# A change to a kernel

A Trainium2 kernel in raw Bass. Each change is traced through the code before it is run; then its result is given, and at the end why.

## The inputs

From the reference program:

~~~python
kernel_name = 'mk_gps_d2_gnn_r32_6c3144'
~~~

The reference program's inputs, by name, type and shape:

~~~text
x: float32 [3125, 256]
src: int32 [50000]
dst: int32 [50000]
edge_weight: float32 [50000]
L0_gnn_Ws: float32 [4, 256, 64]
L0_gnn_bs: float32 [4, 64]
L0_gnn_aw: float32 [4, 129]
L0_gnn_ab: float32 [4]
L0_mix_W_qkv: float32 [256, 768]
L0_mix_b_qkv: float32 [768]
L0_mix_W_out: float32 [256, 256]
L0_mix_b_out: float32 [256]
L0_ffn_gate_w: float32 [256, 16]
L0_ffn_gate_b: float32 [16]
L0_ffn_w1: float32 [16, 256, 512]
L0_ffn_b1: float32 [16, 512]
L0_ffn_w2: float32 [16, 512, 256]
L0_ffn_b2: float32 [16, 256]
L0_ffn_gamma: float32 [256]
L0_ffn_beta: float32 [256]
L1_gnn_W: float32 [256, 256]
L1_gnn_att_src: float32 [4, 64]
L1_gnn_att_dst: float32 [4, 64]
L1_gnn_bias: float32 [256]
L1_mix_w_norm1: float32 [256]
L1_mix_w_qkv: float32 [256, 768]
L1_mix_w_out: float32 [256, 256]
L1_mix_b_out: float32 [256]
L1_mix_w_norm2: float32 [256]
L1_ffn_Wr: float32 [256, 8]
L1_ffn_br: float32 [8]
L1_ffn_W1: float32 [8, 256, 512]
L1_ffn_b1: float32 [8, 512]
L1_ffn_W2: float32 [8, 512, 256]
L1_ffn_b2: float32 [8, 256]
L1_ffn_gamma: float32 [256]
L1_ffn_beta: float32 [256]
~~~

## The kernel

This version passes the check below. Parts that the changes do not touch are left out, as marked.

~~~python
from contextlib import ExitStack
import concourse.bass as bass
from concourse import mybir
F32 = mybir.dt.float32
I32 = mybir.dt.int32
U32 = mybir.dt.uint32
BF16 = mybir.dt.bfloat16
ALU = mybir.AluOpType
ACT = mybir.ActivationFunctionType
AX = mybir.AxisListType.X
P = 128
NN = 3125
NP = 125
TN = 25
D = 256
DC = D // P
H = 4
HD = D // H
# ... lines 19 to 30 left out
G1_BINS = -(-NN // B1)
G1_N = (NE + G1_BINS * (P - 1)) // P
G1_N += -G1_N % 8
W1 = HD + 1
ROW1 = H * W1 + H
TB = 5
NB = TN // TB
# ... lines 38 to 62 left out
class Order:
    def __init__(self, eng, sem):
        self.eng, self.sem, self.n, self.off = eng, sem, 0, None
# ... lines 66 to 71 left out
    def settle(self):
        self.eng.wait_ge(self.sem, self.value())
    def settle_alone(self):
        wait_alone(self.eng, self.sem, self.value())
# ... lines 76 to 80 left out
def wait_alone(eng, sem, value):
    eng.wait_ge(sem, value)
    if not isinstance(value, int):
        eng.nop(nofuse=True)
# ... lines 85 to 114 left out
def group_bins(o, bin_of, column, reached, ps_column, ps_row, iota_groups, nbins, ngroups, s_col, s_row, done):
    o.eng.sem_inc(s_col, 1)
# ... lines 117 to 123 left out
def turn_starts(nc, pe, start, ps_column, ps_row, reached, ident, one, nbins, ngroups, s_col, s_row, done):
    pe.wait_ge(s_col, 2 * done + 1)
    n = start.shape[0]
    nc.tensor.transpose(ps_column[0:nbins, 0:n], start[:, 0:nbins], ident[0:n, 0:n]).then_inc(s_row, 1)
    pe.wait_ge(s_col, 2 * done + 2)
    nc.tensor.matmul(ps_row[0:1, 0:ngroups], one[0:nbins, 0:1], reached[0:nbins, 0:ngroups], start=True, stop=True).then_inc(s_row, 1)
# ... lines 130 to 165 left out
def keep_transposed(act, sem, xT, ps):
    flat = xT.rearrange("p t c n -> p (t c n)")
    act.activation(flat[:, 0:4 * DC * NP].rearrange("p (b n) -> p b n", b=2), ps[:, 0:2, 0:2 * DC * NP], ACT.Copy)
    act.activation(flat[:, 4 * DC * NP:], ps[:, 2, 0:DC * NP], ACT.Copy).then_inc(sem, 1)
# ... lines 170 to 175 left out
        for at, sem, value in stops:
# ... lines 177 to 202 left out
def scatters_landed(pool, s_scat, count):
    for half in range(2):
        pool.wait_ge(s_scat[half], 16 * sum(t // RUN % 2 == half for t in range(count)))
class Memory:
# ... lines 207 to 214 left out
    def ps(self, name, shape, dt=F32):
        bank = self.ctx.enter_context(self.nc.psum_tensor(f"{self.stage}_{name}", [P, 512], dt))
        size = 1
        for n in shape[1:]:
            size *= n
        flat = bank[0:shape[0], 0:size]
        return flat if len(shape) == 2 else flat.rearrange("p (a b) -> p a b", a=shape[1])
    def banks(self, name, n, dt=F32):
        return self.ctx.enter_context(self.nc.psum_tensor(f"{self.stage}_{name}", [P, n, 512], dt))
    def sem(self, name):
        self.sems.append(self.nc.alloc_semaphore(f"{self.stage}_{name}"))
        return self.sems[-1]
def stage_project0(nc, a, k):
    with ExitStack() as ctx:
# ... lines 229 to 272 left out
        wout = m.sb("wout", [P, DC, D])
        bout = m.sb("bout", [NP, D])
# ... lines 275 to 347 left out
        s_mix = m.sem("mixed")
# ... lines 349 to 353 left out
        def _(sp):
# ... lines 355 to 371 left out
            sp.dma_start(bout[:], a["L0_mix_b_out"].partition_broadcast(NP)).then_inc(s_w, 16)
# ... lines 373 to 381 left out
            sp.sem_inc(s_tab, 16)
# ... lines 383 to 389 left out
        def _(pool):
# ... lines 391 to 398 left out
            nc.gpsimd.memset(k["ident"][:], 0.0).then_inc(s_const, 1)
            nc.gpsimd.memset(k["before"][:], 1.0).then_inc(s_const, 1)
            nc.gpsimd.memset(k["one"][:], 1.0).then_inc(s_const, 1)
# ... lines 402 to 417 left out
        def _(act):
# ... lines 419 to 421 left out
            def keep_xT(t):
                wait_alone(act, s_xT, t + 1)
                nc.scalar.activation(xT[:], ps_T[:, 0:DC, 0:NP], ACT.Copy).then_inc(s_xTs, 1)
            def step(t, last):
# ... lines 426 to 429 left out
                for j in range(2):
                    nc.scalar.activation(qkc[:, j, :], qk[:, j, :], ACT.Copy, accum_out=sums[:, j:j + 1]).then_inc(s_sum, 1)
# ... lines 432 to 436 left out
                act.sem_inc(s_sq, 1)
# ... lines 438 to 444 left out
            act.sem_inc(s_sq, 1)
# ... lines 446 to 450 left out
            nc.scalar.activation(kvT[:].rearrange("p a d -> p (a d)"), ps_T[:].rearrange("p a d -> p (a d)"), ACT.Copy).then_inc(s_kvTs, 1)
            act.wait_ge(s_kw, 1)
            nc.scalar.activation(kw[:], ps_mix[:], ACT.Copy).then_inc(s_kws, 1)
            def keep_qvT(t):
                act.wait_ge(s_qvT, t + 1)
                act.wait_ge(s_mix, max(t, 1))
                nc.scalar.activation(qvT[:, t % 2], turned[t % 2][:, :, 0:NP], ACT.Copy).then_inc(s_qvTs, 1)
# ... lines 458 to 460 left out
        def _(dve):
# ... lines 462 to 488 left out
            dve.sem_inc(s_cnt, 1)
# ... lines 490 to 545 left out
            dve.sem_inc(s_var, 1)
            for b in range(0, TN * R1, RB):
                rank_count_bins(o, bin_of1[:], cnt, mask, k["iota"], b, RB)
                dve.sem_inc(s_tally, 1)
            o.settle()
            dve.sem_inc(s_cnt, 1)
# ... lines 552 to 638 left out
            dve.sem_inc(s_mixd, 1)
            def mix(t, b):
                xt = row_of(k["x"], t)
                wait_alone(dve, s_mix, t + 2)
# ... lines 643 to 650 left out
        def _(pe):
            mm = nc.tensor.matmul
# ... lines 653 to 655 left out
            mm(ps_rank[:, 1, 0:G0_BINS], k["one"][:], cnt[:, 0:G0_BINS], start=True, stop=True).then_inc(s_base, 1)
# ... lines 657 to 664 left out
                    last = nc.tensor.transpose(ps_T[:, c, 0:NP], xn[:, c * P:(c + 1) * P], k["ident"][0:NP, 0:NP])
# ... lines 666 to 684 left out
            pe.sem_inc(s_kv, 1)
            pe.wait_ge(s_cnt, 2)
            mm(ps_rank[:, 0, :], k["before"][:], cnt[:], start=True, stop=True)
            mm(ps_rank[:, 1, :], k["one"][:], cnt[:], start=True, stop=True).then_inc(s_base, 1)
# ... lines 689 to 705 left out
                    last = nc.tensor.transpose(pT[:, b, c * P:(c + 1) * P], kv[:, c, b * P:(b + 1) * P], k["ident"][:])
# ... lines 707 to 713 left out
            pe.sem_inc(s_mix, 1)
# ... lines 715 to 719 left out
                        last = nc.tensor.transpose(turned[t % 2][:, j * DC + c, 0:NP], rows[:, t, c * P:(c + 1) * P], k["ident"][0:NP, 0:NP])
                last.then_inc(s_qvT, 1)
            def mix(t):
# ... lines 723 to 728 left out
                last.then_inc(s_mix, 1)
# ... lines 730 to 736 left out
def stage_edges0(nc, a, k):
    with ExitStack() as ctx:
# ... lines 739 to 787 left out
        s_sc = m.sem("scores")
# ... lines 789 to 807 left out
        def _(sp):
# ... lines 809 to 817 left out
        def _(pool):
# ... lines 819 to 838 left out
        def _(dve):
# ... lines 840 to 845 left out
            def scores(s, q, i):
# ... lines 847 to 853 left out
                nc.vector.tensor_tensor(sc, sc, rows[:, q * 2:q * 2 + 2, D:], ALU.add).then_inc(s_sc, 1)
# ... lines 855 to 880 left out
            v.tensor_copy(identb[:], k["ident"][:]).then_inc(s_pick, 1)
# ... lines 882 to 907 left out
            dve.sem_inc(s_srck, 1)
            peeled = o.n
            def step(s, q, i):
# ... lines 911 to 917 left out
                if not over:
# ... lines 919 to 921 left out
                    if first and s == AHEAD:
# ... lines 923 to 926 left out
                        dve.sem_inc(s_digits, 1)
# ... lines 928 to 935 left out
        def _(act):
            def evacuate(s, q):
                act.wait_ge(s_T, s + 1)
                nc.scalar.activation(hotT[:, q % 2], ps_T[q % 2][0:NP, :, 0:P], ACT.Copy).then_inc(s_Tk, 1)
            def keep(s, q):
                block_of = act.value_load(k["bin0"][0:1, bass.ds(s, 1)], min_val=0, max_val=G0_BINS - 1)
# ... lines 942 to 945 left out
            def step(s, q, i):
                if i is not None:
                    act.wait_ge(s_sc, s + 1)
# ... lines 949 to 962 left out
            nc.scalar.activation(turned[:], ps_A[0:G0_BINS, 1, 0:H * NP].rearrange("p (h n) -> p h n", h=H), ACT.Copy).then_inc(s_turnk, 1)
            act.wait_ge(s_const, 2 + H)
            act.sem_inc(s_keep, RING)
# ... lines 966 to 969 left out
        def _(pe):
            def transpose(s, q):
                pe.wait_ge(s_hot, s + 1)
                for j in range(2):
                    halves = hot[:, q * 2 + j, :].bitcast(BF16).rearrange("p (n b) -> p n b", b=2)
                    last = nc.tensor.transpose(ps_T[q % 2][0:NP, j, 0:P], halves[:, :, 1], identb[:])
                last.then_inc(s_T, 1)
# ... lines 977 to 1010 left out
            nc.tensor.matmul(ps_A[:, 0, 0:GROUPS], k["one"][0:1, :], bins[:], start=True, stop=True).then_inc(s_bin, 1)
# ... lines 1012 to 1026 left out
def stage_gate(nc, a, k):
    with ExitStack() as ctx:
# ... lines 1029 to 1052 left out
        earlier = m.sb("earlier", [NP, E0])
# ... lines 1054 to 1082 left out
        def _(sp):
# ... lines 1084 to 1087 left out
        def _(act):
# ... lines 1089 to 1097 left out
            nc.scalar.activation(k["b1T"][:], ps_b[:, 0:E0 * F0 // P], ACT.Copy).then_inc(s_bk, 1)
# ... lines 1099 to 1108 left out
        def _(dve):
# ... lines 1110 to 1118 left out
            def measure(u):
# ... lines 1120 to 1124 left out
                dve.sem_inc(s_var, 1)
# ... lines 1126 to 1131 left out
            def keep_logits(u):
# ... lines 1133 to 1137 left out
                dve.sem_inc(s_Lk, 1)
# ... lines 1139 to 1183 left out
            dve.sem_inc(s_cnt, 1)
            o.done(v.tensor_tensor_scan(earlier[:], k["one"][0:NP, 0:E0], cnt[:], 0.0, ALU.mult, ALU.add))
# ... lines 1186 to 1210 left out
        def _(pe):
            pe.wait_ge(s_w, 16 * 3)
            nc.tensor.transpose(ps_b[:, 0:E0 * F0 // P], b1r[:], k["ident"][0:E0 * F0 // P, 0:E0 * F0 // P]).then_inc(s_b, 1)
# ... lines 1214 to 1219 left out
                        last = nc.tensor.transpose(place[:, c, :], rows[:, u * TB + j, c * P:(c + 1) * P], k["ident"][0:NP, 0:NP])
# ... lines 1221 to 1237 left out
            nc.tensor.matmul(ps_rank[0:NP, 0, :], k["before"][0:NP, 0:NP], cnt[:], start=True, stop=True)
            nc.tensor.matmul(ps_rank[0:NP, 1, :], k["one"][0:NP, 0:NP], cnt[:], start=True, stop=True).then_inc(s_base, 1)
            turn_starts(nc, pe, start, ps_T[:, 0], ps_T[:, 1], reached, k["ident"], k["one"], E0, X_N + 2, s_col, s_row, 0)
def stage_experts(nc, a, k):
    with ExitStack() as ctx:
# ... lines 1243 to 1282 left out
        s_h = m.sem("hidden_made")
# ... lines 1284 to 1288 left out
        def turns(eng, step, count=X_N):
# ... lines 1290 to 1303 left out
        def _(pool):
# ... lines 1305 to 1316 left out
        def _(sp):
# ... lines 1318 to 1353 left out
        def _(act):
            def keep_x(s, q):
                act.wait_ge(s_xT, s + 1)
                nc.scalar.activation(xT[:, q % 2], ps_x[q % 2][:], ACT.Copy).then_inc(s_xTk, 1)
            def copy_w1(s):
                e = expert(act, s)
                if after(s, 1):
                    wait_alone(act, s_h, s)
                else:
                    act.wait_ge(s_col, PLANE)
                nc.scalar.activation(w1[:].rearrange("p c f -> p (c f)"), k["w1"][:, bass.ds(e, 1), :, :].rearrange("p a c f -> p (a c f)"),
                                     ACT.Copy).then_inc(s_w1, 1)
# ... lines 1366 to 1382 left out
        def _(dve):
# ... lines 1384 to 1389 left out
            dve.sem_inc(s_digits, 1)
# ... lines 1391 to 1408 left out
            def keep_h(s, q):
                e = expert(dve, s)
                wait_alone(dve, s_h, s + 1)
# ... lines 1412 to 1429 left out
        def _(pe):
# ... lines 1431 to 1433 left out
                    last = nc.tensor.transpose(ps_x[q % 2][:, c, :], xs[:, q, c * P:(c + 1) * P], k["ident"][:])
                last.then_inc(s_xT, 1)
            def first_product(s, q):
# ... lines 1437 to 1442 left out
                last.then_inc(s_h, 1)
# ... lines 1444 to 1471 left out
def stage_project1(nc, a, k):
    with ExitStack() as ctx:
# ... lines 1474 to 1477 left out
        w, qT, kvz, rms, x, rows = k["w_p1"], k["qT"], k["kvz"], k["rms"], k["x"], k["normed"]
# ... lines 1479 to 1481 left out
        att = m.sb("att", [P, 2, D])
# ... lines 1483 to 1497 left out
        lin = m.sb("lin", [NP, TB, H * W1])
# ... lines 1499 to 1510 left out
        ps_T = m.banks("ps_T", 3)
        ps_p = m.banks("ps_p", 2)
        ps_v = m.banks("ps_v", 2)
        ps_kv = m.ps("ps_kv", [P, DC * (P + 1)])
# ... lines 1515 to 1527 left out
        s_q = m.sem("q_made")
# ... lines 1529 to 1542 left out
        s_sc = m.sem("score_rows")
# ... lines 1544 to 1552 left out
        def _(sp):
            for j, name in enumerate(("L1_gnn_att_src", "L1_gnn_att_dst")):
                sp.dma_start(att[:, j, :], a[name].rearrange("h o -> (h o)").partition_broadcast(P)).then_inc(s_w, 16)
# ... lines 1556 to 1565 left out
            extra = B1 * G1_BINS - NN
            sp.dma_start(k["table1"][NN:B1 * G1_BINS, :], zrow[0:extra, :]).then_inc(s_zero, 16)
            sp.dma_start(k["score1"][NN:, :], zrow[0:extra, 0:2 * H]).then_inc(s_zero, 16)
            sp.dma_start(k["table1"][B1 * G1_BINS:, :], zrow[:]).then_inc(s_zero, 16)
            to = k["table1"][0:NN, :].rearrange("(p t) d -> p t d", p=NP)
            for t in range(TN):
                sp.wait_ge(s_vxk, t + 1)
                sp.dma_start(to[:, t, 0:H * W1], lin[:, t % TB, :]).then_inc(s_tab, 16)
            sp.wait_ge(s_sc, 1)
            for rows_ in (slice(0, EVEN), slice(EVEN, NP)):
                sp.dma_start(to[rows_, :, H * W1:], score[rows_, :, 0:H]).then_inc(s_zero, 16)
# ... lines 1577 to 1583 left out
        def _(pool):
# ... lines 1585 to 1605 left out
        def _(act):
# ... lines 1607 to 1612 left out
            def normalise(u):
                act.wait_ge(s_back, u + 1)
                for j, t in enumerate(columns(u)):
                    last = nc.scalar.activation(rows[:, t, :], x[:, t, :], ACT.Identity, scale=unroots[:, u, 1, j:j + 1], bias=back[:, t:t + 1])
                last.then_inc(s_xn, 1)
            def keep_tile(t, j):
                act.wait_ge(s_vx, t + 1)
                nc.scalar.activation(lin[:, j, :].rearrange("p (h c) -> p h c", h=H)[:, :, 0:HD],
                                     ps_v[0:NP, t % 2, 0:D].rearrange("p (h c) -> p h c", h=H), ACT.Copy, scale=rms[:, t:t + 1])
                nc.scalar.activation(score[:, t, :], ps_v[0:NP, t % 2, D:D + 2 * H], ACT.Copy, scale=rms[:, t:t + 1]).then_inc(s_vxk, 1)
                act.wait_ge(s_low, t + 1)
                nc.scalar.activation(low[:, j, :], low[:, j, :], ACT.Exp)
                nc.scalar.activation(val[:, j, :, 0:P], ps_p[0:NP, t % 2, D:].rearrange("p (c n) -> p c n", c=DC), ACT.Copy).then_inc(s_exp, 1)
            def project(u):
# ... lines 1627 to 1633 left out
                for j, t in enumerate(columns(u)):
# ... lines 1635 to 1644 left out
            for c in range(DC):
                last = nc.scalar.activation(w[:, c, 0:3 * D], w[:, c, 0:3 * D], ACT.Copy, scale=n1[:, c:c + 1])
# ... lines 1647 to 1653 left out
        def _(dve):
# ... lines 1655 to 1714 left out
            def project(u):
# ... lines 1716 to 1721 left out
                dve.wait_ge(s_q, n)
# ... lines 1723 to 1760 left out
            def clear(n):
                size = G1_BINS * (W1 + 1) // 3
# ... lines 1763 to 1767 left out
            for c in range(DC):
                for j in range(2):
                    o.settle()
                    o.done(v.tensor_tensor(wprod[:], w[:, c, 3 * D:4 * D], att[:, j, :], ALU.mult))
# ... lines 1772 to 1774 left out
            dve.sem_inc(s_wa, 1)
# ... lines 1776 to 1805 left out
            dve.sem_inc(s_sc, 1)
# ... lines 1807 to 1809 left out
            for c in range(DC):
                o.done(v.tensor_tensor(kvz[:, c, 0:P], kvs_of[c][:, 0:P], same[:], ALU.mult))
                o.done(v.tensor_scalar(kvz[:, c, P:], heads, kvs_of[c][:, P:], None, ALU.mult))
# ... lines 1813 to 1820 left out
        def _(pe):
            mm = nc.tensor.matmul
# ... lines 1823 to 1825 left out
            mm(ps_kv, zrow[:, 0:P], w[:, 0, 0:DC * (P + 1)], start=True, stop=False, skip_group_check=True)
            def state(t):
                pe.wait_ge(s_k, t + 1)
                for c in range(DC):
                    last = mm(kvs_of[c], key[:, t % TB, c * P:(c + 1) * P], val[:, t % TB, c, :], start=False, stop=False, skip_group_check=True)
                last.then_inc(s_kv, 1)
            def turn(u):
# ... lines 1833 to 1835 left out
                for j, place in enumerate(tile_places(ps_T)):
                    for c in range(DC):
                        last = nc.tensor.transpose(place[:, c, :], rows[:, u * TB + j, c * P:(c + 1) * P], k["ident"][0:NP, 0:NP])
                last.then_inc(s_xT, 1)
            def queries(u):
                pe.wait_ge(s_xTk, u + 1)
                for part, t0, n, bank, at in PIECES:
                    for c in range(DC):
                        last = mm(ps_T[:, bank, at:at + n * NP].rearrange("p (t n) -> p t n", t=n), w[:, c, part * P:(part + 1) * P],
                                  xT[:, t0:t0 + n, c, :], start=c == 0, stop=c == DC - 1)
                last.then_inc(s_q, 1)
            for u in range(NB):
# ... lines 1848 to 1851 left out
                for j, t in enumerate(columns(u)):
                    if t >= 2:
                        pe.wait_ge(s_k, t - 1)
                    for c in range(DC):
                        last = mm(ps_p[0:NP, t % 2, :], xT[:, j, c, :], w[:, c, D:3 * D], start=c == 0, stop=c == DC - 1)
# ... lines 1857 to 1859 left out
                    for c in range(DC):
                        last = mm(ps_v[0:NP, t % 2, 0:D + 2 * H], xT[:, j, c, :], w[:, c, 3 * D:], start=c == 0, stop=c == DC - 1)
# ... lines 1862 to 1865 left out
            mm(ps_kv, zrow[:, 0:P], w[:, 0, 0:DC * (P + 1)], start=False, stop=True, skip_group_check=True).then_inc(s_kv, 1)
            pe.wait_ge(s_l, 1)
            nc.tensor.transpose(ps_T[0:H, 0, 0:NP], least[:], k["ident"][0:NP, 0:NP]).then_inc(s_lT, 1)
            pe.wait_ge(s_l, 2)
            mm(ps_T[:, 1, 0:H], leastb[:], k["ident"][0:H, 0:H], start=True, stop=True).then_inc(s_lT, 1)
def stage_edges1(nc, a, k):
    with ExitStack() as ctx:
        m = Memory(nc, ctx, "e1")
        TG = 8
# ... lines 1875 to 1878 left out
        SPLIT = 3
        HALF = TG // 2
        PARTS = [slice(0, G1_BINS // 2), slice(G1_BINS // 2, G1_BINS)]
        MIXED = (TN - 1) // 2
        wout, bout, n2, normed, kvz = k["wout_p1"], k["bout_p1"], k["n2"], k["normed"], k["kvz"]
        spare = k["record1"].rearrange("p e f -> p (e f)")
        att = spare[0:NP, 0:D]
        attT = spare[:, D:D + DC * NP].rearrange("p (c n) -> p c n", c=DC)
# ... lines 1887 to 1893 left out
        nodes = m.sb("nodes", [P, G1_BINS, 2 * H])
        to = m.sb("to", [P, G1_BINS])
        own = m.sb("own", [P, G1_BINS])
        ownrow = k["q_room"][:, 0:G1_BINS * W1].rearrange("p (k w) -> p k w", k=G1_BINS)
        acc = k["sums1"].rearrange("p (b w) -> p b w", b=G1_BINS)
        at = G1_BINS * (W1 + 1)
        state = k["room"][:, at:at + RING * TG * (W1 + 1)].rearrange("p (j q w) -> p j q w", j=RING, q=TG)
        at += RING * TG * (W1 + 1)
# ... lines 1902 to 1905 left out
        turned = m.sb("turned", [G1_BINS, 2, P])
        left = m.sb("left", [P, G1_N])
        pick = left[0:G1_BINS]
# ... lines 1909 to 1920 left out
        scale = m.sb("scale", [P, RING, TG])
        tos3 = m.sb("tos3", [P, SPLIT, G1_N], BF16)
        z3 = m.sb("z3", [P, SPLIT, TG], BF16)
        spreads = m.sb("spreads", [P, TG, 2, SPLIT, H], BF16)
        found = m.sb("found", [P, 2 * TG, H])
        score = m.sb("score", [P, TG, H])
        ex = m.sb("ex", [P, TG, H])
        zend = m.sb("zend", [P, 2, G1_BINS])
# ... lines 1929 to 1939 stand in the diff
        s_binT = m.sem("block_scores_turned")
        s_binTk = m.sem("block_scores_turned_kept")
        s_bin = m.sem("blocks_spread")
        s_pick = m.sem("picks_ready")
        s_tos = m.sem("tile_scores")
        s_rows = [m.sem(f"rows{j}") for j in range(RING)]
        s_hot = m.sem("one_hot")
        s_hot4 = m.sem("one_hot_over_heads")
        s_hT = m.sem("one_hot_T")
        s_hTk = m.sem("one_hot_T_kept")
# ... lines 1950 to 1953 left out
        s_sc = m.sem("scores")
        s_ex = m.sem("exponentials")
        s_wt = m.sem("weights")
        s_scale = m.sem("scales")
        s_agg = m.sem("added_up")
        s_acc = m.sem("accumulated")
        s_keep = m.sem("sums_kept")
        s_end = m.sem("own_differences")
        s_oe = m.sem("own_exponentials")
# ... lines 1963 to 1969 stand in the diff
        s_att = m.sem("mix_rows")
        s_attT = m.sem("mix_rows_turned")
        s_attTk = m.sem("mix_rows_turned_kept")
        s_mix = m.sem("mix_outputs")
        s_h = m.sem("mix_added")
        s_x = m.sem("x_added")
        s_sq = m.sem("mix_squares")
        s_var = m.sem("mix_variance")
# ... lines 1978 to 1995 left out
        def known(i):
            return isinstance(i, int)
        def mixing(i, j, u, odd, even):
            if not known(i):
                (odd if j % 2 == 0 else even)(u * 2 + j // 2)
            elif i % 2:
                odd((i - 1) // 2)
            else:
                even((i - 2) // 2)
        def a_tile(t):
            return not known(t) or 0 <= t < TN
        def row_of(t3, t):
            return t3[:, bass.ds(t, 1), :].rearrange("p a d -> p (a d)")
        def sums_of(j):
            return ps_A2[:, j % 2 * 2:j % 2 * 2 + 2]
# ... lines 2011 to 2013 left out
        def _(sp):
            by_lane = k["score1"].rearrange("(n k) c -> n (k c)", n=B1)
            rows_of = k["table1"][0:B1 * G1_BINS, :].rearrange("(n k) d -> n k d", n=B1)
# ... lines 2017 to 2019 left out
            sp.wait_ge(s_num, TN)
            for h in range(H):
                sp.dma_start(ownrow[h * B1:(h + 1) * B1], rows_of[:, :, h * W1:(h + 1) * W1]).then_inc(s_own, 16)
            for n, part in enumerate(PARTS):
# ... lines 2024 to 2028 left out
        def _(pool):
# ... lines 2030 to 2045 left out
        def _(dve):
# ... lines 2047 to 2055 left out
            def mark(i, j, u):
                dve.wait_ge(s_rows[j], 128 * (u + 1 + (j == RING - 1)))
                dve.wait_ge(s_hot, i + 1)
                v.tensor_tensor(by_head(marked[:]), over_heads(j), spread(rows[:, j, :, H * W1:].unsqueeze(3), P, TG, H, B1),
                                ALU.mult).then_inc(s_mk, 1)
            def scores(i, j):
                sc = score[:]
                wait_alone(dve, s_S, i + 1)
                o.done(v.tensor_reduce(found[:], ps_S.rearrange("p x (c h) -> p x h c", c=SPLIT), AX, ALU.add))
                to_and_top = found[:].rearrange("p (t a) h -> p t a h", a=2)
                o.settle()
                o.done(v.tensor_tensor(sc, rows[:, j, :, H * W1:], to_and_top[:, :, 0], ALU.add))
# ... lines 2068 to 2070 left out
                v.tensor_tensor(sc, sc, to_and_top[:, :, 1], ALU.subtract).then_inc(s_sc, 1)
            def ready_to_add(i, j):
                wait_alone(dve, s_scale, i + 1)
                if not (known(i) and i < RING):
                    wait_alone(dve, s_keep, (i - RING + 1) * TG)
                v.tensor_copy(state[:, j, :, W1], tiles_of(tops, i, 1))
                wait_alone(dve, s_agg, i + 1)
            def add_tile(i, j, q):
                before = state[:, j, q - 1, 0:W1] if q else state[:, (j - 1) % RING, TG - 1, 0:W1]
                if not (known(i) and i == 0 and q == 0):
                    dve.wait_ge(s_acc, i * TG + q)
                v.scalar_tensor_tensor(state[:, j, q, 0:W1], before, scale[:, j, q:q + 1], sums_of(j)[:, q // HALF, q % HALF * W1:(q % HALF + 1) * W1],
# ... lines 2083 to 2087 left out
            def in_head_column(out, parts):
                shape = [P, TG, SPLIT, H]
                return v.tensor_tensor(out, spread(parts.rearrange("p c t -> p t c").unsqueeze(3), *shape),
                                       spread(headsel[:].unsqueeze(1).unsqueeze(1), *shape), ALU.mult)
            def raise_tops(i, add):
                to_i = tiles_of(tos, i)
                o.done(in_head_column(spreads[:, :, 0], tos3[:, :, bass.ds(i * TG, TG)]))
                wait_alone(dve, s_mT, i + 1)
                o.done(v.tensor_reduce(most[:].rearrange("p (b t) -> p b t", b=2),
                                       ps_mT[:].rearrange("p b (t e) -> p b t e", t=HALF), AX, ALU.max))
                add(0)
# ... lines 2099 to 2106 stand in the diff
                o.done(v.tensor_tensor(z[:, 0, :], tiles_of(tops, i), to_i, ALU.add))
                o.done(v.tensor_tensor(z[:, 1, :], tiles_of(tops, i, 1), to_i, ALU.add))
                add(3)
                o.settle()
                o.done(v.scalar_tensor_tensor(z[:], z[:], 0.2, z[:], ALU.mult, ALU.max))
                add(4)
                o.settle()
                o.done(v.tensor_copy(z3[:, 0], z[:, 1, :]))
# ... lines 2115 to 2120 left out
                o.settle_alone()
# ... lines 2122 to 2127 left out
                o.settle_alone()
                dve.sem_inc(s_spr, 1)
# ... lines 2130 to 2141 left out
            o.done(v.tensor_copy(bins[:], k["bin1"][:]))
# ... lines 2143 to 2145 left out
            v.tensor_copy(identb[:], k["ident"][:]).then_inc(s_const, 1)
# ... lines 2147 to 2152 left out
            v.tensor_copy(acc[:, :, W1], own[:]).then_inc(s_const, 1)
            dve.wait_ge(s_bin, 1)
            spread_bins = ps_mT[:, 0, 0:G1_N]
            v.tensor_scalar(pick[:], spread_bins[0:G1_BINS], k["number"][0:G1_BINS, :], None, ALU.is_equal).then_inc(s_pick, 1)
# ... lines 2157 to 2162 left out
            o.done(v.tensor_copy(tos[:], ps_A2[:, 0, 0:G1_N]))
            o.done(v.tensor_copy(owns[:], ps_A2[:, 1, 0:G1_N]))
# ... lines 2165 to 2174 left out
            def divide(t):
                wait_alone(dve, s_num, t + 1)
                v.tensor_scalar(z8[:], ps_num[:, :, P:], 1e-6, None, ALU.add).then_inc(s_den, 1)
# ... lines 2178 to 2181 left out
                v.tensor_tensor(att.rearrange("p (c h n) -> p c h n", c=DC, h=4), ps_num[:, :, 0:P].rearrange("p c (h n) -> p c h n", h=4),
                                spread(z8[:].unsqueeze(3), *parts), ALU.mult).then_inc(s_att, 1)
            def add_mix(t):
                wait_alone(dve, s_mix, t + 1)
                v.scalar_tensor_tensor(row_of(normed, t), row_of(normed, t), rms[:, bass.ds(t, 1)], ps_out, ALU.mult, ALU.add).then_inc(s_h, 1)
                wait_alone(dve, s_h, t + 1)
                v.tensor_tensor(row_of(k["x"], t), row_of(k["x"], t), row_of(normed, t), ALU.add).then_inc(s_x, 1)
            def add_gbias(u):
                if u == 0:
                    dve.wait_ge(s_x, TN)
# ... lines 2192 to 2202 stand in the diff
                adds = not (known(i) and i < 2)
                def add(q):
                    if adds:
                        add_tile(i - 2, two_before, q)
                if not over:
                    mark(i, j, u)
                if not (known(i) and (i < 1 or i > TURNS)):
                    scores(i - 1, before)
                if not over:
                    one_hot(i + 1, (j + 1) % RING)
                if not (known(i) and (i < 1 or i > TURNS)):
# ... lines 2214 to 2216 left out
                if not over:
                    raise_tops(i, add)
                    mixing(i, j, u, odd, even)
                    if known(i) and GBIAS_FROM <= i < GBIAS_FROM + NB:
# ... lines 2221 to 2230 left out
            o.done(v.tensor_tensor(zend[:, 1, :], acc[:, :, W1], to[:], ALU.add))
# ... lines 2232 to 2237 left out
            for part in PARTS:
                own_part, sums = ownrow[:, part, :], acc[:, part, 0:W1]
                w = acc[:, part, HD:W1]
                n = part.stop - part.start
                o.done(v.tensor_tensor(own_part, own_part, spread(own[:, part].unsqueeze(2), P, n, W1), ALU.mult))
# ... lines 2243 to 2254 left out
            dve.wait_ge(s_x, TN)
            for t in range(TN):
                o.done(v.scalar_tensor_tensor(normed[:, t, :], normed[:, t, :], rs[:, t:t + 1], n2, ALU.mult, ALU.mult))
            o.settle()
            o.done(v.tensor_tensor(k["x"][:], k["x"][:], normed, ALU.add))
        @block.scalar
        def _(act):
            def keep_hot(i, j):
# ... lines 2263 to 2271 stand in the diff
                                         ACT.Copy).then_inc(s_keep, 1)
            def over_heads(i, q):
                wait_alone(act, s_hot, i + 1)
                nc.scalar.activation(hot4[:, q % 2].rearrange("p t (h n) -> p t h n", h=H), spread(hot[:, q].unsqueeze(2), P, TG, H, B1),
                                     ACT.Copy).then_inc(s_hot4, 1)
            def stage_q(t):
                if not (known(t) and t == 0):
# ... lines 2279 to 2299 stand in the diff
                if u is not None:
                    over_heads(i + 1, (j + 1) % RING)
                if not (known(i) and i < 3):
                    keep_sums(i - 3, (j - 3) % RING)
                if u is not None:
                    mixing(i, j, u, odd, even)
                    keep_hot(i + 1, (j + 1) % RING)
# ... lines 2307 to 2309 left out
            nc.scalar.activation(turned[:], ps_mT[0:G1_BINS, 1, 0:2 * P].rearrange("p (a b) -> p a b", a=2), ACT.Copy).then_inc(s_binTk, 1)
# ... lines 2311 to 2319 left out
        def _(pe):
            mm = nc.tensor.matmul
            def turn_hot(i, j):
                wait_alone(pe, s_hot4, i + 1)
                if not (known(i) and i == 0):
                    wait_alone(pe, s_hTk, i)
# ... lines 2326 to 2328 left out
            def turn_marked(i):
                wait_alone(pe, s_mk, i + 1)
                for q in range(TG):
                    last = nc.tensor.transpose(ps_mT[:, q // HALF, q % HALF * P:(q % HALF + 1) * P], marked[:, q, :], k["ident"][:])
                last.then_inc(s_mT, 1)
            def add_up(i, j):
                wait_alone(pe, s_wt, i + 1)
                for q in range(TG):
                    at = q % HALF * W1
                    for h in range(H):
                        last = mm(sums_of(j)[h * B1:(h + 1) * B1, q // HALF, at:at + W1], weight[:, q, h * B1:(h + 1) * B1],
                                  rows[:, j, q, h * W1:(h + 1) * W1], start=True, stop=True)
                last.then_inc(s_agg, 1)
            def spread_to_edges(i, j):
                wait_alone(pe, s_spr, i + 1)
                wait_alone(pe, s_hTk, i + 1)
                for q in range(TG):
                    last = mm(ps_S[:, 2 * q:2 * q + 2, :].rearrange("p a x -> p (a x)"), hotT[:, j % 2, q, :], spreads[:, q].rearrange("p a c h -> p (a c h)"),
                              start=True, stop=True)
                last.then_inc(s_S, 1)
# ... lines 2349 to 2385 stand in the diff
            for n, t in enumerate((to, own)):
                last = nc.tensor.transpose(ps_mT[0:G1_BINS, 1, n * P:(n + 1) * P], t[:], k["ident"][:])
            last.then_inc(s_binT, 1)
            pe.wait_ge(s_binTk, 1)
            pe.wait_ge(s_pick, 1)
            for n in range(2):
                last = mm(ps_A2[:, n, 0:G1_N], turned[:, n, :], pick[:], start=True, stop=True)
            last.then_inc(s_tos, 1)
            turn_hot(0, RING - 1)
            turns(pe, step, range(1))
def stage_ffn1(nc, a, k, out):
    with ExitStack() as ctx:
# ... lines 2398 to 2412 left out
        added = m.sb("added", [NP, D])
# ... lines 2414 to 2447 left out
        ps_T = m.banks("ps_T", 3)
        ps_h2 = m.banks("ps_h", 2)
        ps_h = [ps_h2[:, 0, 0:3 * NP], ps_h2[:, 1, 0:3 * NP], ps_T[:, 0, 0:3 * NP], ps_T[:, 1, 0:3 * NP]]
        ps_y = [m.ps(f"ps_y{i}", [P, D]) for i in range(2)]
        ps_r = m.banks("ps_r", 1)[:, 0, :]
        ps_total, ps_logit, ps_share = ps_r[:, 0:DC], ps_r[0:1, 16:16 + E1], ps_r[:, 32:32 + TOPK]
        ps_b1, ps_of, ps_b2 = ps_y[1][:, 0:E1 * FC], ps_r[0:E1, 128:128 + NP], ps_r[0:NP, 256:256 + D]
        s_att = [m.sem(f"attended{u}") for u in range(NB)]
# ... lines 2456 to 2482 left out
        s_h = m.sem("hidden_made")
# ... lines 2484 to 2499 left out
        def _(sp):
            attended = k["attended1"][0:NN, :].rearrange("(p t) d -> p t d", p=NP)
            for u in range(NB):
                for half in HALVES:
                    sp.dma_start(rows[half, group(u), :], attended[half, group(u), :]).then_inc(s_att[u], 16)
# ... lines 2505 to 2515 left out
            for n, (begin, end) in enumerate(ENDS):
# ... lines 2517 to 2521 left out
        def _(pool):
            for u in range(NB):
                pool.wait_ge(s_xn, u + 1)
                for t in columns(u):
# ... lines 2526 to 2529 left out
                    nc.gpsimd.tensor_tensor(added[:], rows[:, 0, :] if t == 1 else added[:], rows[:, t, :], ALU.add).then_inc(s_add, 1)
        @block.scalar
        def _(act):
# ... lines 2533 to 2550 left out
            for n, row in enumerate((route[:], route[:], share[:, 1:2])):
# ... lines 2552 to 2555 left out
            e = [act.value_load(expert[0:1, r:r + 1], min_val=0, max_val=E1 - 1) for r in range(TOPK)]
            nc.scalar.activation(w1[:, 1].rearrange("p c f -> p (c f)"), of_w1[:, bass.ds(e[1], 1), :].rearrange("p a n -> p (a n)"),
                                 ACT.Copy).then_inc(s_c1b, 1)
            act.wait_ge(s_b1k, 1)
            for r in range(TOPK):
                nc.scalar.activation(b1[:, r, :], b1_all[:, bass.ds(e[r], 1), :].rearrange("p a c -> p (a c)"), ACT.Copy).then_inc(s_b1c, 1)
# ... lines 2562 to 2568 left out
            def hidden(u):
                if u >= 2:
                    act.wait_ge(s_y, (u - 1) * TB)
                for f in range(FF):
                    for b, (j, n) in enumerate(HB):
                        i = u * PER + f * len(HB) + b
                        act.wait_ge(s_h, i + 1)
# ... lines 2576 to 2588 left out
        def _(dve):
# ... lines 2590 to 2602 left out
            def add(u):
                dve.wait_ge(s_att[u], 32)
# ... lines 2605 to 2669 left out
            e = [dve.value_load(expert[0:1, r:r + 1], min_val=0, max_val=E1 - 1) for r in range(TOPK)]
# ... lines 2671 to 2683 left out
            dve.sem_inc(s_tot, 1)
# ... lines 2685 to 2708 left out
            for n, (begin, end) in enumerate(ENDS):
# ... lines 2710 to 2725 left out
        def _(pe):
            mm = nc.tensor.matmul
            one = k["one"]
            def turn(u):
                if u:
                    pe.wait_ge(s_xTk, u)
                for j, place in enumerate(tile_places(ps_T)):
                    for c in range(DC):
                        last = nc.tensor.transpose(place[:, c, :], rows[:, u * TB + j, c * P:(c + 1) * P], k["ident"][0:NP, 0:NP])
                last.then_inc(s_xT, 1)
            pe.wait_ge(s_w, 16 * 4)
            nc.tensor.transpose(ps_b1, b1_rows[:], k["ident"][0:E1 * FC, 0:E1 * FC]).then_inc(s_b1, 1)
# ... lines 2738 to 2741 left out
            for c in range(DC):
                last = mm(ps_total[:, c:c + 1], added[:, c * P:(c + 1) * P], one[0:NP, 0:1], start=True, stop=True)
            last.then_inc(s_sum, 1)
            pe.wait_ge(s_tot, 1)
            for c in range(DC):
                last = mm(ps_logit, total[:, c:c + 1], wr[:, c, :], start=c == 0, stop=c == DC - 1)
# ... lines 2748 to 2750 left out
            def first_product(u):
                for f in range(FF):
                    for b, (j, n) in enumerate(HB):
# ... lines 2754 to 2760 left out
                        for c in range(DC):
                            last = mm(ps_h[i % 4][:, 0:n * NP].rearrange("p (t n) -> p t n", t=n), w1[:, f // FC, c, f % FC * P:(f % FC + 1) * P],
                                      xT[:, u * TB + j:u * TB + j + n, c, :], start=c == 0, stop=c == DC - 1)
                        last.then_inc(s_h, 1)
            def second_product(u):
                pe.wait_ge(s_hk, (u + 1) * PER)
                for j, t in enumerate(columns(u)):
                    if t >= 2:
                        pe.wait_ge(s_yk, t - 1)
                    for f in range(FF):
                        last = mm(ps_y[t % 2][0:NP, :], hT[u % 2][:, f, j, :], w2[:, f // FC, f % FC, :], start=f == 0, stop=f == FF - 1)
# ... lines 2772 to 2775 left out
            mm(ps_share, one[0:1, :], share[:], start=True, stop=True)
            mm(ps_of, share_of[:], one[0:1, 0:NP], start=True, stop=True).then_inc(s_sh, 1)
            pe.wait_ge(s_shk, 1)
            mm(ps_b2, weight_of[:], b2_all[:], start=True, stop=True).then_inc(s_b2, 1)
# ... lines 2780 to 2785 left out
def build(nc, a, out):
    with ExitStack() as ctx:
# ... lines 2788 to 2792 left out
        k = {
# ... lines 2794 to 2797 left out
            "ident": keep("ident", [P, P]),
            "before": keep("before", [P, P]),
            "one": keep("one", [P, P]),
# ... lines 2801 to 2805 left out
            "bin1": keep("bin1", [1, G1_N], I32),
# ... lines 2807 to 2816 left out
            "table1": dram("table1", [B1 * G1_BINS + P, ROW1]),
            "plane1": dram("plane1", [P, G1_N]),
            "score1": dram("score1", [B1 * G1_BINS, 2 * H]),
            "attended1": dram("attended1", [B1 * G1_BINS, D]),
# ... lines 2821 to 2823 left out
        with ExitStack() as late:
# ... lines 2825 to 2835 left out
            for name, shape in (("wout_p1", [P, DC, D]), ("bout_p1", [NP, D]), ("n2", [NP, D]), ("gbias", [NP, D]), ("kvz", [P, DC, P + 4]),
                                ("q_room", [P, G1_BINS * W1]), ("room", [P, TOPK * TN * D]), ("rec", [P, G1_N + 8, 2]), ("plane", [P, 2, G1_N])):
# ... lines 2838 to 2840 left out
            with nc.sbuf_tensor("w_p1", [P, DC, 4 * D + 2 * H], F32) as w_p1:
# ... lines 2842 to 2866 left out
~~~

## The check

Each version is built for the chip and then run in the instruction-level simulator with its race detector on. The run must end, and the outputs must be finite and agree with the reference within bounds. A version can fail by a data race, a semaphore race, a deadlock, NaN or inf, wrong values, a read of memory that it has not written, or a refusal by the build. The simulator fills memory that was never written with NaN and refuses most reads of bytes that still belong to an earlier tile.

## Change 1, to the kernel above

~~~diff
--- before.py
+++ after.py
@@ -1929,11 +1929,14 @@
         ps_hT1 = m.banks("ps_hT", 1)
         ps_hT = ps_hT1[:, 0, :].bitcast(BF16).rearrange("p (t e) -> p t e", t=TG)
         ps_mT = m.banks("ps_mT", 2)
-        ps_S = m.ps("ps_S", [P, 2 * TG, SPLIT * H])
+        ps_S1 = m.banks("ps_S", 1)
+        SPREADS = 2 * TG * SPLIT * H
+        ps_S = ps_S1[:, 0, 0:SPREADS].rearrange("p (x a) -> p x a", x=2 * TG)
         ps_A2 = m.banks("ps_A", 4)
-        ps_num = ps_mT[0:NP, 0, 0:DC * (P + 4)].rearrange("p (c n) -> p c n", c=DC)
-        ps_out = ps_mT[0:NP, 1, 0:D]
-        ps_attT = ps_hT1[:, 0, 0:DC * NP].rearrange("p (c n) -> p c n", c=DC)
+        SUMS = HALF * W1
+        ps_num = ps_A2[0:NP, 2:4, SUMS:SUMS + P + 4]
+        ps_out = ps_S1[0:NP, 0, SPREADS:SPREADS + D]
+        ps_attT = ps_A2[:, 0, SUMS:SUMS + DC * NP].rearrange("p (c n) -> p c n", c=DC)
         s_in = m.sem("nodes_in")
         s_own = m.sem("own_rows")
         s_const = m.sem("const_ready")
@@ -1963,7 +1966,6 @@
         s_done = m.sem("averaged")
         s_out = m.sem("written")
         s_q = m.sem("q_staged")
-        s_top = m.sem("marked_scores_read")
         s_num = m.sem("mix_numerators")
         s_den = m.sem("mix_denominators")
         s_rz = m.sem("mix_reciprocals")
@@ -2099,8 +2101,7 @@
                 o.settle()
                 o.done(v.tensor_tensor(most[:], most[:], tiles_of(owns, i), ALU.max))
                 add(1)
-                o.settle_alone()
-                dve.sem_inc(s_top, 1)
+                o.settle()
                 o.done(v.tensor_tensor_scan(tiles_of(tops, i, 1), tiles_of(same, i), most[:], column(tops, i * TG), ALU.mult, ALU.max))
                 add(2)
                 o.settle()
@@ -2192,11 +2193,11 @@
                 xs = k["x"][:, u * TB:(u + 1) * TB, :]
                 o.done(v.tensor_tensor(xs, xs, spread(gbias.unsqueeze(1), NP, TB, D), ALU.add))
             def odd(t):
+                if a_tile(t - 2):
+                    add_mix(t - 2)
+            def even(t):
                 if a_tile(t):
                     divide(t)
-            def even(t):
-                if a_tile(t):
-                    add_mix(t)
             def step(i, j, u):
                 over = u is None
                 before, two_before = (j - 1) % RING, (j - 2) % RING
@@ -2263,9 +2264,11 @@
                 act.wait_ge(s_hT, i + 1)
                 nc.scalar.activation(hotT[:, j % 2], ps_hT[:], ACT.Copy).then_inc(s_hTk, 1)
             def keep_sums(i, j):
+                _, blocks = nc.values_load_multi_w_load_instructions(
+                    k["bin1"][0:1, bass.ds(i * TG, TG)], engines=[mybir.EngineType.Activation], min_val=0, max_val=G1_BINS - 1,
+                    skip_runtime_bounds_check_because="each is a count of blocks begun, less one")
                 wait_alone(act, s_acc, i * TG + TG)
-                for q in range(TG):
-                    block_of = act.value_load(k["bin1"][0:1, bass.ds(i * TG + q, 1)], min_val=0, max_val=G1_BINS - 1)
+                for q, block_of in enumerate(blocks):
                     if not (known(i) and i == 0 and q == 0):
                         wait_alone(act, s_keep, i * TG + q)
                     nc.scalar.activation(acc[:, bass.ds(block_of, 1), :].rearrange("p a w -> p (a w)"), state[:, j, q, :],
@@ -2279,21 +2282,20 @@
                     wait_alone(act, s_num, t)
                 nc.scalar.activation(q, k["qT"][:, bass.ds(t, 1), :, :].rearrange("p a c n -> p (a c) n"), ACT.Copy).then_inc(s_q, 1)
             def keep_attT(t):
-                if a_tile(t):
-                    wait_alone(act, s_attT, t + 1)
-                    nc.scalar.activation(attT, ps_attT, ACT.Copy).then_inc(s_attTk, 1)
+                wait_alone(act, s_attT, t + 1)
+                nc.scalar.activation(attT, ps_attT, ACT.Copy).then_inc(s_attTk, 1)
             def add_squares(t):
                 wait_alone(act, s_h, t + 1)
                 nc.scalar.activation(square, row_of(normed, t), ACT.Square, accum_out=k["ms"][:, bass.ds(t, 1)]).then_inc(s_sq, 1)
             def odd(t):
+                if a_tile(t):
+                    stage_q(t)
+            def even(t):
                 if a_tile(t - 1):
-                    add_squares(t - 1)
-            def even(t):
-                if a_tile(t + 1):
-                    stage_q(t + 1)
+                    keep_attT(t - 1)
+                if a_tile(t - 2):
+                    add_squares(t - 2)
             def step(i, j, u):
-                if u is not None:
-                    mixing(i, j, u, lambda t: None, keep_attT)
                 if not (known(i) and (i < 1 or i > TURNS)):
                     act.wait_ge(s_sc, i)
                     nc.scalar.activation(ex[:], score[:], ACT.Exp).then_inc(s_ex, 1)
@@ -2349,37 +2351,43 @@
             def step(i, j, u):
                 if u is not None:
                     turn_marked(i)
-                    mixing(i, j, u, lambda t: None, room_for_hot)
+                    mixing(i, j, u, odd, even)
                     turn_hot(i + 1, (j + 1) % RING)
                 if not (known(i) and i < 1):
                     add_up(i - 1, (j - 1) % RING)
                 if u is not None:
-                    mixing(i, j, u, lambda t: numerators(t, i), lambda t: outputs(t, i))
                     spread_to_edges(i, j)
-                    mixing(i, j, u, lambda t: turn_mix(t, i), lambda t: None)
-            def room_for_hot(t):
+            def later(t):
+                return not (known(t) and t == 0)
+            def numerators(t):
+                wait_alone(pe, s_q, t + 1)
+                if later(t):
+                    wait_alone(pe, s_att, t)
+                for c in range(DC):
+                    last = mm(ps_num[:, c, :], q[:, c, :], kvz[:, c, :], start=True, stop=True)
+                last.then_inc(s_num, 1)
+            def turn_mix(t):
+                wait_alone(pe, s_att, t + 1)
+                if later(t):
+                    wait_alone(pe, s_attTk, t)
+                for c in range(DC):
+                    last = nc.tensor.transpose(ps_attT[:, c, :], att[:, c * P:(c + 1) * P], k["ident"][0:NP, 0:NP])
+                last.then_inc(s_attT, 1)
+            def outputs(t):
+                wait_alone(pe, s_attTk, t + 1)
+                if later(t):
+                    wait_alone(pe, s_h, t)
+                for c in range(DC):
+                    mm(ps_out, attT[:, c, :], wout[:, c, :], start=c == 0, stop=False)
+                mm(ps_out, k["one"][0:1, 0:NP], bout[0:1, :], start=False, stop=True).then_inc(s_mix, 1)
+            def odd(t):
+                if a_tile(t - 2):
+                    outputs(t - 2)
+            def even(t):
+                if a_tile(t - 1):
+                    turn_mix(t - 1)
                 if a_tile(t):
-                    wait_alone(pe, s_attTk, t + 1)
-            def numerators(t, i):
-                if a_tile(t):
-                    wait_alone(pe, s_top, i + 1)
-                    wait_alone(pe, s_q, t + 1)
-                    for c in range(DC):
-                        last = mm(ps_num[:, c, :], q[:, c, :], kvz[:, c, :], start=True, stop=True)
-                    last.then_inc(s_num, 1)
-            def turn_mix(t, i):
-                if a_tile(t):
-                    wait_alone(pe, s_att, t + 1)
-                    wait_alone(pe, s_hTk, i + 2)
-                    for c in range(DC):
-                        last = nc.tensor.transpose(ps_attT[:, c, :], att[:, c * P:(c + 1) * P], k["ident"][0:NP, 0:NP])
-                    last.then_inc(s_attT, 1)
-            def outputs(t, i):
-                if a_tile(t):
-                    wait_alone(pe, s_top, i + 1)
-                    for c in range(DC):
-                        mm(ps_out, attT[:, c, :], wout[:, c, :], start=c == 0, stop=False)
-                    mm(ps_out, k["one"][0:1, 0:NP], bout[0:1, :], start=False, stop=True).then_inc(s_mix, 1)
+                    numerators(t)
             pe.wait_ge(s_const, 1)
             mm(ps_mT[:, 0, 0:G1_N], k["one"][0:1, :], bins[:], start=True, stop=True).then_inc(s_bin, 1)
             pe.wait_ge(s_const, 2)
~~~

### Trace

1. The hunks, in order.
- PSUM views: `ps_S` becomes a view of `ps_S1` bank 0, columns 0 to 191. `ps_out` follows it at 192 to 447. `ps_num` moves to `ps_A2` banks 2 and 3, columns 260 to 391. `ps_attT` moves to `ps_A2` bank 0, columns 260 to 509.
- `s_top` is dropped, with its increment in `raise_tops`; `settle_alone` becomes `settle`.
- DVE: `odd(t)` does `add_mix(t-2)`, `even(t)` does `divide(t)`.
- ACT `keep_sums`: eight block indices come from one multi-load on `bin1`.
- ACT: `odd` stages q; `even` does `keep_attT(t-1)` and `add_squares(t-2)`, all after `keep_sums`.
- PE: `mixing` runs once, between `turn_marked(i)` and `turn_hot(i+1)`. `numerators`, `turn_mix` and `outputs` get new waits.

2. Sizes. `W1 = 65`, `HALF = 4`, `SUMS = 260`. The numerators end at 260+132 = 392, `ps_attT` at 260+250 = 510, and `ps_out` at 192+256 = 448. All are at most 512 fp32, so each matmul stays in one 2 KiB bank. `ps_num[:, c, :]` picks bank 2+c. The previous 4-bank and 2-bank allocations keep their counts, and `ps_S` already took a full bank. Space is not a problem.

3. Turn numbering. `mixing` gives `(i-1)//2` for odd i, `(i-2)//2` for even i, and `u*2 + j//2` in the loop. These agree for ring length 4 and i = 4u+j+1. Thus even i has odd j, and `sums_of(j)` is banks 2 and 3; odd i has banks 0 and 1. First trips: i=0 is even(-1), nothing; i=1 is odd(0), q 0 staged; i=2 is numerators(0) and divide(0); i=4 is turn_mix(0), numerators(1), keep_attT(0); i=5 is outputs(0) and add_mix(0); i=6 is add_squares(0).

4. Do the waits form a cycle? At i=4 PE `turn_mix(0)` wants `s_att` 1, given by `divide(0)` at i=2. `numerators(1)` wants `s_q` 2, given by ACT at i=3, and `s_att` 1. `divide(1)` wants `s_num` 2, given by PE before `turn_hot(5)`. ACT `keep_attT(0)` wants `s_attT` 1, already issued at i=4. At i=5 `outputs(0)` wants `s_attTk` 1. With an unknown t whose value is 0, `wait_alone(pe, s_h, t)` waits for 0 and passes. The steady turns progress.

5. The last tile. `add_mix(24)` is now at odd(26), i=53, where it was at i=50. `add_squares(24)` is at i=54. `add_gbias(0)` waits `s_x` for 25 on the same DVE queue, so a `GBIAS_FROM` of 52 or less would stall. The definitions of `GBIAS_FROM` and `TURNS` are left out, so this cannot be decided here.

6. Byte reuse in the mixer. Can `divide(t)` overwrite `att` while `turn_mix(t-1)` reads it? `turn_mix(t-1)` precedes `numerators(t)` on PE. Matmuls complete in program order, and `divide(t)` waits for `s_num` t+1. Can `keep_attT(t-1)` overwrite `attT` under `outputs(t-2)`? That product comes before `turn_mix(t-1)` on PE, whose `s_attT` ACT awaits. For `ps_out`, `wait_alone(pe, s_h, t)` covers the previous read. These bytes are ordered.

7. Accumulation bits. `outputs` opens with `start=c == 0` in the `ps_S` bank, which clears bits in that bank, not data. Its three matmuls are adjacent on PE, and each spread product is its own start/stop group. The `add_up` products are likewise single groups, so the sums are not corrupted by lost bits.

8. Is a PE write to a shared bank ordered with the other engines' reads? Take i=4. PE at i=3 ran `add_up(2)`: i=2 has j=1, so it wrote banks 2 and 3, columns 0 to 259. DVE reads those sums at turn 4, through `adds`, `add_tile(i - 2, two_before, q)` with two_before=1. These calls sit inside `raise_tops(4)`, after `wait_alone(dve, s_mT, i + 1)`.
PE at turn 4 passes `turn_marked(4)`, which waits only for `mark(4)`, and then enters even(1): `turn_mix(0)`, then `numerators(1)`. Its waits are `s_q` 2 and `s_att` 1, both satisfied by turns 3 and 2. It then writes banks 2 and 3 at columns 260 to 391, partitions 0 to 124. DVE, released by the same `s_mT` 5, is reading banks 2 and 3 on all 128 partitions. No semaphore relates `numerators(1)` to `add_tile(2, 1, q)`.

9. Does disjointness of columns close it? The Trainium skill's page on PSUM says that two different engines on one bank and quadrant at once collide even at disjoint columns, and that it is software that must guard by bank and quadrant. The removed `wait_alone(pe, s_top, i + 1)` stood before the old numerators and outputs. The new waits replace its byte protection only; none carries the DVE's reads of the sums.

10. The `ps_S` bank at odd turns, i=5. DVE order is `mark(5)`, then `scores(4)`, whose `tensor_reduce` reads `ps_S`. PE after `turn_marked(5)` needs only `s_mk` 6, then `outputs(0)` needs `s_attTk` 1. So `outputs(0)` may write columns 192 to 447 while the reduce reads 0 to 191 of the same bank. Later in the turn `spread_to_edges(5)` waits for `s_spr` 6, given inside `raise_tops`. DVE `add_mix(0)`, after `raise_tops`, reads `ps_out` in the bank those products write. Neither pair is ordered.

11. Bank 0 at even turns. `turn_mix(0)` at i=4 writes bank 0. DVE's reads of sums 1 there ended in turn 3, before `mark(4)`, so that is safe as DVE completion is carried by `o` and `s_mk` as far as printed. The ACT read is different: `keep_attT(0)` reads bank 0 after `keep_sums(1)`, while PE goes on to `add_up(3)`, j=2, banks 0 and 1. Its wait `s_wt` depends on the exponentials, which ACT issued before `mixing`. Nothing makes `add_up(3)` wait for `s_attTk` 1. That is a third unordered pair.

12. `keep_sums` loads: `bin1` is int32 and was written in earlier stages, and slice `i*TG` to `i*TG+7` is the same eight words as before. The builder's return form is not shown; the two-value unpack cannot be checked. The `s_keep` chain is unchanged.

13. Changing `settle_alone` to `settle` leaves the scan's wait on `most` in place; the lone increment that needed the nop is gone. `q` is restaged under `wait_alone(act, s_num, t)` as before.

14. Weighing. Byte ownership, shapes and accumulation hold. Steps 8, 10 and 11 show PE writing PSUM banks that DVE or ACT reads with nothing ordering them. The earliest is at the first turns, i=2 for the even pair if sums 0 are still being added, and it recurs at nearly every mixing turn. The unseen `GBIAS_FROM` could stall only much later. The forecast is a data race in the form of a PSUM bank conflict. The remaining doubt is whether the detector counts disjoint columns of one bank.

Verdict before the run: it fails with a data race (chance of passing: 35 in 100).

### Result

The version failed with a data race.

~~~text
PsumBankConflict: PSUM bank conflict (core 0): DVE READ(e1_ps_A) and the earlier PE WRITE(e1_ps_A) both use PSUM bank 6, partitions 0-31, and nothing orders them: the earlier instruction is PE instruction #3518 and engine DVE is only synchronized with PE instructions through #3517.
Prior Instruction I-18441 :  PE Matmult wait:S[e1_q_staged]>=1 out=[dt.float32@e1_ps_A_set+1284:[[2048, 125], [1, 132]]] in=[dt.float32@kvz_set:[[264, 128], [1, 132]], dt.float32@keep_record1_set+506:[[782, 128], [1, 125]]] start_tensor_calc=True stop_tensor_calc=True tile_size=(128, 128) tile_position=(0, 0) 
Current Instruction I-14493 : DVE TensorScalarPtr out=[dt.float32@room_set+8052:[[12800, 128], [1, 65]]] in=[dt.float32@room_set+7986:[[12800, 128], [1, 65]], dt.float32@e1_scale_set+24:[[32, 128], [1, 1]], dt.float32@e1_ps_A_set+1024:[[2048, 128], [1, 65]]] op0=AluOpType.mult reverse0=False op1=AluOpType.add reverse1=False apply_transpose=False is_tensor_scalar_addr=False is_scalar_tensor_tensor=True is_tensor_tensor_scan=False negate_second_output=False  update:S[e1_accumulated]++1
~~~

## Trying a fix

Step 8 found this fault: PE #3518 is the first `numerators` product, and the DVE TensorScalarPtr is an `add_tile` read of bank 6. A repair must order every crossing between engines in the shared banks, so the pairs of steps 10 and 11 need waits too.

~~~diff
--- before.py
+++ after.py
@@ -2354,11 +2354,23 @@
                     mixing(i, j, u, odd, even)
                     turn_hot(i + 1, (j + 1) % RING)
+                    mixing(i, j, u, numerators_read, rows_read)
                 if not (known(i) and i < 1):
                     add_up(i - 1, (j - 1) % RING)
                 if u is not None:
+                    mixing(i, j, u, outputs_read, lambda t: None)
                     spread_to_edges(i, j)
+            def numerators_read(t):
+                if a_tile(t - 1):
+                    wait_alone(pe, s_att, t)
+            def rows_read(t):
+                if a_tile(t - 1):
+                    wait_alone(pe, s_attTk, t)
+            def outputs_read(t):
+                if a_tile(t - 2):
+                    wait_alone(pe, s_h, t - 1)
             def later(t):
                 return not (known(t) and t == 0)
             def numerators(t):
+                wait_alone(pe, s_acc, (t * 2 + 1) * TG)
                 wait_alone(pe, s_q, t + 1)
                 if later(t):
@@ -2368,4 +2380,5 @@
                 last.then_inc(s_num, 1)
             def turn_mix(t):
+                wait_alone(pe, s_acc, (t * 2 + 2) * TG)
                 wait_alone(pe, s_att, t + 1)
                 if later(t):
@@ -2375,4 +2388,5 @@
                 last.then_inc(s_attT, 1)
             def outputs(t):
+                wait_alone(pe, s_sc, t * 2 + 5)
                 wait_alone(pe, s_attTk, t + 1)
                 if later(t):
~~~

`numerators(t)` runs at i=2t+2 and now waits for the adds of tile i-2, whose `s_acc` total is (2t+1)*TG. `outputs` waits for the `ps_S` reduce, and `add_up` and `spread_to_edges` wait for the mixer's reads. The printed queues show no cycle, since each awaited event precedes its turn's mixer wait. The risks are the left-out makers of `s_scale`, the placing of the last `add`, and a `GBIAS_FROM` below 53, which would stall DVE on `s_x`. Chance of passing: 72 in 100.

The patched version passed the check.

The run confirms that the version with these waits builds, ends and passes; it was not run on a chip. The patch cures the fault and keeps the new PSUM places. It gives up overlap: PE holds `turn_hot` and `add_up` behind the turn's adds at even turns. By step 11 the `s_acc` wait in `turn_mix` is likely more order than needed. No wait was tested alone. The reason given before the run for the absence of a cycle is wrong for two waits: `s_attTk` in `rows_read` and `s_h` in `outputs_read` are raised after that turn's mixer waits on `s_attT` and `s_mix`. They close no cycle because PE has already issued the `turn_mix` or `outputs` that those mixer waits need.

## Why change 1 failed

The deciding rule is in the message and on the Trainium skill's PSUM page: engines collide per bank and 32-partition quadrant, even at disjoint columns. Before the change `ps_num` lay in `ps_mT`, guarded by `s_top`, and only `add_up` wrote the `ps_A2` banks in the loop lines printed. A chip would raise `PSUM_COLLISION` whenever the two accesses overlap, and the read could return wrong data; not run.

The trace in hindsight. The forecast was right. Steps 8 and 9 decided it, and step 14 named the reported turn, i=2. Step 11 miscounts: its "third unordered pair" is the fourth, since step 8 names one and step 10 names two.

Step 3's ring length of 4 rested on a left-out line; the scale stride of 32 = 4·8 confirms it. The result settles step 14's doubt: the checker counts disjoint columns. It also shows that step 12's unpack builds. The patched version leaves the DVE lines as they were, with `add_mix(24)` at turn 53, and its run ends, so step 5's stall does not occur. The further pairs of steps 10 and 11 follow from the code but were not reported; the patched version orders them.

One more crossing was not listed in the trace: `divide` reads `ps_num` in banks 2 and 3, which `add_up` writes in the next, odd turn. The patched version puts a wait for `s_att` between them. By the reasoning of step 11 this pair was already ordered: `turn_marked` in that odd turn waits for `s_mk`, which DVE raises after `divide`.

To carry over. When a PSUM view moves into spare columns of a bank in use, list every other engine's access to that bank and quadrant, and find the semaphore that orders each against the new write or read; disjoint columns do not count.
